# Two transformer layers: FP4 layer, then attention with routed top-two experts

A Trainium2 kernel in raw Bass, and a series of changes to it. Each change is traced through the code, then its result is given.

The kernel walks one list of steps: for each of eight rows it runs 64 attention steps ("o"), and in the last row it inserts expert-tile steps ("ye") after the steps named in `INSERT`. Each engine runs its own program: PE fills PSUM, the scalar engine does exponentials and roundings, the vector engine does maxima, residues, norms and tile copies, Pool does roots, residues and scatters, and SP loads and stores. Short PSUM results share four `ps_small` banks in the fixed order of `small_order`; `into` waits until the use four places earlier has been freed (`small_free`), and readers wait on `small_full`. Layer 0 of the next batch is threaded through a row by `L0_AT` on PE and the scalar engine and by the cuts of `L0_DVE` on the vector engine. The routed results are scattered to DRAM, gathered by Pool after the last tile, and added by `combine`.

## The inputs

The reference program's inputs, by name, type and shape:

~~~text
L0_attn_x: float32 [8, 512, 128]
L0_attn_W1q: float32 [128, 128]
L0_attn_b1q: float32 [128]
L0_attn_W2q: float32 [128, 128]
L0_attn_b2q: float32 [128]
L0_attn_W1k: float32 [128, 128]
L0_attn_b1k: float32 [128]
L0_attn_W2k: float32 [128, 128]
L0_attn_b2k: float32 [128]
L0_attn_W1v: float32 [128, 128]
L0_attn_b1v: float32 [128]
L0_attn_W2v: float32 [128, 128]
L0_attn_b2v: float32 [128]
L0_attn_ln_w: float32 [128]
L0_attn_ln_b: float32 [128]
L0_ffn_w_gate: float32 [352, 128]
L0_ffn_w_up: float32 [352, 128]
L0_ffn_w_down: float32 [128, 352]
L1_attn_Wq: float32 [128, 1024]
L1_attn_bq: float32 [1024]
L1_attn_Wk: float32 [128, 64]
L1_attn_bk: float32 [64]
L1_attn_Wv: float32 [128, 64]
L1_attn_bv: float32 [64]
L1_attn_Wo: float32 [1024, 128]
L1_attn_bo: float32 [128]
L1_ffn_Wg: float32 [128, 8]
L1_ffn_bg: float32 [8]
L1_ffn_W1: float32 [8, 128, 512]
L1_ffn_b1: float32 [8, 512]
L1_ffn_W2: float32 [8, 512, 128]
L1_ffn_b2: float32 [8, 128]
~~~

## The kernel

This version passes the check below. Parts that the changes do not touch are left out, as marked.

~~~python
from contextlib import ExitStack
import numpy as np
import concourse.bass as bass
from concourse import mybir
F32 = mybir.dt.float32
F32R = mybir.dt.float32r
U32 = mybir.dt.uint32
ALU = mybir.AluOpType
ACT = mybir.ActivationFunctionType
X = mybir.AxisListType.X
P = 128
EPS = 1e-5
BLOCK = 16
FP4_MAX = 6.0
MAGIC = 1.5 * 2.0 ** 23
class Ring:
    def __init__(self, banks, order):
        self.total, self.place = [0] * banks, {}
        for n, name in enumerate(order):
            assert name not in self.place, name
            self.place[name] = (n % banks, self.total[n % banks])
            self.total[n % banks] += 1
    def at(self, name):
        return self.place[name]
class Links:
    def __init__(self, engine, semaphore):
        self.engine, self.semaphore, self.count = engine, semaphore, 0
    def __call__(self, instruction):
        instruction.then_inc(self.semaphore, 1)
        self.count += 1
        self.engine.wait_ge(self.semaphore, self.count)
class Step:
    def __init__(self, kind, r, k, g=None, t=None, m=None):
        self.kind, self.r, self.k, self.g, self.t, self.m = kind, r, k, g, t, m
def two_layers(nc, a, out):
    NB, S, D = a["L0_attn_x"].shape
    TT = S // P
    I0 = a["L0_ffn_w_gate"].shape[0]
    DK = a["L1_attn_Wk"].shape[1]
    H = a["L1_attn_Wq"].shape[1] // DK
    E = a["L1_ffn_Wg"].shape[1]
    HID = a["L1_ffn_W1"].shape[2]
    HC = HID // P
    IC = -(-I0 // P)
    IW = [min(P, I0 - P * c) for c in range(IC)]
    NBI, NBD = I0 // BLOCK, D // BLOCK
    SCALE0 = 1.0 / float(np.sqrt(np.float32(D * 256)))
    SCALE1 = 1.0 / float(np.sqrt(DK))
    assert (D, DK, TT, HC, E) == (P, 64, 4, 4, 8) and H % 4 == 0
    TOKENS = NB * S
    TILES = 2 * TOKENS // S + E - 1
    ZONE = TOKENS
    SLOTS = E * ZONE + S
    ROW = P + 1
    LANDING = 1 + 2 * TOKENS + TILES * S
    ATT = H * TT
    PAIR = 2 * TT
    BEHIND = 2
    LAG = 3
    WIDE = 6
    PARTS = 4
    HEADS = 6
    LEAD = 3
    RAW = 3
    TILE = 32
    SMALL = 4
    OUTB = 2
    WT, XT, YT, YM, TO = 4, 2, 2, 3, 8
    INSERT = {15: 8, 23: 8, 31: 7}
    assert sum(INSERT.values()) == TILES
    FIRST_BEFORE = 45
    LAST_AFTER = ATT + 8
    DIRECT = 6
    LAST_NORM_AT = {6: ATT, 7: ATT + 3}
    LAST_WO_AT = [None, ATT, ATT + 4]
    WO_AT = [ATT - 10, ATT + 17]
    BO_AT = ATT - 8
    NORM_AT = [2 * PAIR * (p // 2) + 29 + 2 * (p % 2) for p in range(H // 2)]
    L0_AT = {1: -7, 2: -7, 3: -3, 4: -3, 5: 1, 6: 1, 13: 1, 14: 1, 7: 5, 8: 5, 9: 9, 10: 9, 15: 13, 16: 13, 17: 13,
             19: 17, 20: 17, 21: 25, 22: 25, 23: 33, 24: 33, 25: 37, 26: 37, 27: 41}
    L0_SLOTS = 29
    L0_DVE = [-14, -11, -11, -10, -8, -6, -5, -2, 2, 6, 14, 14, 15, 18, 19, 20, 21, 22, 23, 24, 26, 27, 29, 31,
              34, 34, 35, 38, 40, 42, 43, 44, 44]
    X_LOAD_AT = 45
    BEGIN_AT = {46: "xt", 48: "k", 50: "vg", 58: "rk"}
    GATE_EXP_AT = 51
    GATE_CUTS = [52, 53, 55, 56]
    SLOT_CUTS = [59, 60, 61]
    TABLE_CUTS = [61, 62, 62, 63]
    ROWS_AT, WEIGHTS_AT = 10, [1, 5, 10, 13]
    COMBINE_AT = [46 + 2 * n for n in range(NB)]
    SPLIT_STEPS = [6 + 3 * j for j in range(2 * E)]
    steps = [Step("pre", -1, k) for k in range(FIRST_BEFORE, ATT)]
    g_of, tile_at, count, tile = {}, {}, 0, 0
    for r in range(NB):
        for k in range(ATT):
            steps.append(Step("o", r, k, count))
            g_of[r, k] = count
            count += 1
            for _ in range(INSERT.get(k, 0) if r == NB - 1 else 0):
                tile_at[tile] = count // HC
                for m in range(HC):
                    steps.append(Step("ye", r, k, count, tile, m))
                    count += 1
                tile += 1
    LAST = count
    for k in range(ATT, LAST_AFTER):
        steps.append(Step("post", NB - 1, k, LAST + k - ATT))
    by_g = {st.g: st for st in steps if st.g is not None}
    tile_of = {i: t for t, i in tile_at.items()}
    def head_at(k):
        return 2 * (k // PAIR) + k % 2, k % PAIR // 2
    def last_step(gh):
        r, h = divmod(gh, H)
        return g_of[r, PAIR * (h // 2) + PAIR - 2 + h % 2]
    def y_of(st):
        return HC * st.t + st.m
    def behind(st, by):
        return by_g.get(st.g - by) if st.g is not None else None
    def block_end(st):
        past = behind(st, BEHIND)
        return past if past is not None and past.kind == "o" and past.k % 4 == 3 else None
    def pair_end(st, after):
        past = behind(st, BEHIND + after)
        if past is None or past.kind != "o" or past.k % PAIR != PAIR - 1:
            return None
        return past.r * (H // 2) + past.k // PAIR
    def direct(pair):
        return pair >= (NB - 1) * (H // 2) + DIRECT
    def tile_end(st):
        past = behind(st, LAG + 1)
        return past.t if past is not None and past.kind == "ye" and past.m == HC - 1 else None
    def tile_events(st):
        if st.g is None:
            return []
        here, c = divmod(st.g, TT)
        use, i = {0: ("tx", here + 1), 2: ("ty", here - 2)}.get(c, (None, None))
        return [(use, tile_of[i])] if i in tile_of else []
    def row_steps(st):
        if st.kind == "ye":
            return []
        return [(r, k) for r, k in ((st.r - 1, st.k + ATT), (st.r, st.k)) if 0 <= r and (k < ATT or r == NB - 1 or st.r > r)]
    def head_events(st):
        if st.kind not in ("pre", "o"):
            return []
        p, s = divmod(st.k, PAIR)
        gh, events = H * st.r + 2 * p, []
        ahead_ = gh + LEAD + s // TT
        if s % TT == 1 and 0 <= ahead_ + 1 < H * NB:
            events.append(("q", ahead_ + 1))
        if 0 <= ahead_ < H * NB:
            events.append(("mx", ahead_, s % TT))
        if s == TT + 1 and 0 <= gh + 2 < H * NB:
            events.append(("mt", (gh + 2) // 2))
        return events
    def split_head(st):
        if st.kind not in ("pre", "o") or st.k % TT != 2:
            return None
        gh = H * st.r + 2 * (st.k // PAIR) + LEAD + 1 + st.k % PAIR // TT
        return gh if 0 <= gh < H * NB else None
    def wo_at(r, part):
        if part == 0 or r < NB - 1:
            return WO_AT[part] if part < 2 else None
        return LAST_WO_AT[part]
    def norm_at(r):
        at_ = dict(enumerate(NORM_AT))
        if r == NB - 1:
            at_ = {**at_, **LAST_NORM_AT}
        return at_
    def project_events(st):
        return [("wo", r, part) for r, k in row_steps(st) for part in range(3) if k == wo_at(r, part)]
    def l0_events(st):
        if st.kind not in ("pre", "o"):
            return []
        return [("l0", n, s) for n, k in ((st.r + 1, st.k), (st.r + 2, st.k - ATT)) if 0 < n < NB
                for s, at in L0_AT.items() if at == k]
    def begin_events(st):
        if st.kind not in ("pre", "o") or st.r + 1 >= NB or st.k not in BEGIN_AT:
            return []
        return [(BEGIN_AT[st.k], st.r + 1)]
    def l0_uses(n, s):
        return {
            1: [("x0t", n)], 3: [("hq", n), ("hk", n), ("hv", n)], 5: [("qt", n), ("kt", n), ("v0", n)],
            7: [("s0", n, j) for j in range(TT)], 9: [("o0", n)], 13: [("xqt", n)],
            15: [("g0", n, i) for i in range(TT)],
            17: [("u0", n, 0)], 19: [("u0", n, 1), ("ht", n, 0)], 21: [("dn", n, 0), ("u0", n, 2), ("ht", n, 1)],
            23: [("dn", n, 1), ("u0", n, 3), ("ht", n, 2)], 25: [("dn", n, 2), ("ht", n, 3)], 27: [("dn", n, 3)],
        }.get(s, [])
    TURN_WEIGHT = {3: 0, 5: 1, 9: 2}
    def weight_uses(s):
        return [("wt", TURN_WEIGHT[s], c) for c in range(IC)] if s in TURN_WEIGHT else []
    small_order = [u for s in range(L0_SLOTS) for u in l0_uses(0, s) + weight_uses(s)]
    for st in steps:
        small_order += head_events(st) + tile_events(st) + project_events(st)
        small_order += [u for _, n, s in l0_events(st) for u in l0_uses(n, s)] + begin_events(st)
    ring = Ring(SMALL, small_order)
    out_place, out_uses = {}, [0] * OUTB
    for st in steps:
        names = []
        if st.kind == "o" and st.k % PAIR == TT - 1:
# ... lines 201 to 207 left out
    x_rows = nc.dram_tensor("x_rows", [SLOTS, ROW], F32, kind="Internal").ap()
    y_rows = nc.dram_tensor("y_rows", [LANDING, P], F32, kind="Internal").ap()
    w_rows = nc.dram_tensor("w_rows", [E, P, 4, HID], F32, kind="Internal").ap()
    scratch_s = nc.dram_tensor("sums_scratch", [2, 4, S], F32, kind="Internal").ap()
    scratch_r = nc.dram_tensor("inverse_scratch", [4, S], F32, kind="Internal").ap()
    ctx = ExitStack()
    with ctx:
        def sb(name, shape, dt=F32):
            return ctx.enter_context(nc.sbuf_tensor(name, shape, dt))
        def sem(name):
            return ctx.enter_context(nc.semaphore(name))
# ... lines 219 to 233 left out
        ARENA = 11
        at = nc.sbuf_base + (-nc.sbuf_base) % 64
        sb("arena", [P, ARENA * S + 32])
        def over(name, shape, slot, dt=F32):
            assert slot * S + int(np.prod(shape[1:])) <= ARENA * S + 32
            return nc.alloc_sbuf_tensor_at(name, shape, dt, offset=at + slot * S * 4)
# ... lines 240 to 295 left out
        bank = [ctx.enter_context(nc.psum_tensor(f"bank{i}", [P, S], F32)) for i in range(8)]
# ... lines 297 to 329 left out
        N_EARLY, N_SMALL, N_CONSTS = 14, 9, 11
        def copies(w):
            return [w[..., d, :] for d in range(2)]
# ... lines 333 to 337 left out
        def read_out(eng, name):
            i, n = ring.at(name)
            eng.wait_ge(small_free[i], n + 1)
        def filled(eng, name):
            i, n = ring.at(name)
            eng.wait_ge(small_full[i], n + 1)
            return ps_small[i], small_free[i]
        def emptied(eng, name):
            b, n = out_place[name]
            eng.wait_ge(out_free[b], n + 1)
        def landed(eng, t):
            eng.wait_ge(y_scattered[t % TO], TT * (t // TO + 1) * 16)
        block = ctx.enter_context(nc.Block())
        @block.sync
        def _(sp):
            def early(dst, src):
                sp.dma_start(dst, src).then_inc(w_l0, 16)
            def load_x(n):
                sp.dma_start(xin[:], a["L0_attn_x"][n].rearrange("(i p) d -> p i d", p=P)).then_inc(x_loaded, 16)
# ... lines 357 to 373 left out
            def stage_expert(j):
                e, second = divmod(j, 2)
                if j >= 4:
                    sp.wait_ge(expert_l, j - 4 + 1)
                src = a["L1_ffn_W2"][e].rearrange("(c p) f -> p c f", p=P) if second else a["L1_ffn_W1"][e]
                dst = stage[:, j % 4, :]
                sp.dma_start(dst.rearrange("p (c f) -> p c f", c=HC) if second else dst, src).then_inc(w_staged[j % 4], 16)
            def store_expert(e):
                sp.wait_ge(expert_l, 2 * e + 2)
                sp.dma_start(w_rows[e], w_t[:, e % WT, :, :].bitcast(F32)).then_inc(w_stored[e % WT], 16)
            def load_inverse(pair):
                sp.wait_ge(normed, max(pair - 1, 0))
                for b in range(2):
                    sp.dma_start(inv[DK * b:DK * b + DK, pair % 2, :], scratch_r[2 * (pair % 2) + b].partition_broadcast(DK))\
                      .then_inc(inv_loaded[pair % 2], 16)
# ... lines 389 to 414 left out
            def load_tile_weights(t):
                if t >= WT:
                    emptied(sp, ("y", t - WT))
                else:
                    sp.wait_ge(table_set, 1)
                ew = sp.value_load(tb_u[0:1, 1, t:t + 1], min_val=0, max_val=E - 1)
# ... lines 421 to 427 left out
            def load_tile_rows(t):
                if t == 0:
                    sp.wait_ge(scattered, 2 * TT * NB * 16)
                if t >= XT:
                    filled(sp, ("tx", t - XT))
                    sp.wait_ge(to_set, t - XT + 1)
                row = sp.value_load(tb_u[0:1, 0, t:t + 1], min_val=0, max_val=E * ZONE)
                sp.dma_start(x_m[:, t % XT, :, :], x_rows[bass.ds(row, S), :].rearrange("(p i) c -> p i c", p=P))\
                  .then_inc(xm_loaded[t % XT], 16)
            def store_out(n):
                if n < NB - 1:
                    sp.wait_ge(out_ready, n + 1)
                else:
                    read_out(sp, ("wo", n, 2))
                sp.dma_start(out[n].rearrange("(i p) d -> p i d", p=P), xres[:, n, :, :]).then_inc(stored, 16)
            for st in steps:
# ... lines 444 to 448 left out
                if st.kind == "o" and st.r == 0:
                    for j, k in enumerate(SPLIT_STEPS):
                        if st.k == k - 4:
                            stage_expert(j)
                        if st.k == k + 2 and j % 2:
                            store_expert(j // 2)
                if st.kind in ("o", "ye") and st.r == NB - 1:
# ... lines 456 to 460 left out
                    if st.kind == "o" and st.k == ROWS_AT:
                        for t in range(XT):
                            load_tile_rows(t)
                    here, c = divmod(st.g, TT)
                    if c == 2:
                        t = tile_of.get(here + 1, -1) + XT
                        if XT <= t < TILES:
                            load_tile_rows(t)
                    if c == 0:
                        t = tile_of.get(here - 2, -1) + WT
                        if WT <= t < TILES:
                            load_tile_weights(t)
# ... lines 473 to 479 left out
        def _(pool):
# ... lines 481 to 498 left out
            def root():
                roots[0] += 1
                pool.wait_ge(var_set, roots[0])
                pool.tensor_tensor(rs[:, 1, :], rs[:, 0, :], power[:], ALU.pow).then_inc(root_set, 1)
            root()
            pool.memset(every[:], 1.0).then_inc(consts, 1)
            pool.memset(ones[:], 1.0)
            pool.iota(tile_no[:], [[1, TILES]], 0, 0, allow_small_or_imprecise_dtypes=True).then_inc(consts, 1)
            pool.iota(zone_at[:], [[ZONE, E]], 0, 0, allow_small_or_imprecise_dtypes=True).then_inc(consts, 1)
            pool.iota(ahead[:, 0, :], [[ZONE, E]], 0, 0, allow_small_or_imprecise_dtypes=True).then_inc(consts, 1)
            pool.iota(spare[:], [[S, TILES], [1, TT]], 1 + 2 * TOKENS, TT, allow_small_or_imprecise_dtypes=True).then_inc(consts, 1)
            pool.memset(zeros[:], 0.0).then_inc(consts, 1)
            pool.wait_ge(split_h, 1)
            for hi, lo in zip(copies(wk_h), copies(wk_l)):
                pool.tensor_tensor(lo, stage_k, hi.bitcast(F32), ALU.subtract)
            pool.tensor_tensor(wvg_l[:], stage_vg, wvg_h[:].bitcast(F32), ALU.subtract)
            for n in range(2):
                pool.wait_ge(split_h, n + 2)
                src = raw[:, n, :].rearrange("p (h d) -> p h d", d=DK)
                for hi, lo in zip(copies(wq_h[:, 8 * n:8 * n + 8]), copies(wq_l[:, 8 * n:8 * n + 8])):
                    ins = pool.tensor_tensor(lo, src, hi.bitcast(F32), ALU.subtract)
                ins.then_inc(split_l, 1)
            def zero(n):
                if n == 0:
                    pool.wait_ge(consts, N_CONSTS)
                    pool.dma_start(x_rows[E * ZONE:, :].rearrange("(p i) c -> p (i c)", p=P), zeros[:]).then_inc(zeroed[0], 16)
                for e in range(E):
                    pool.dma_start(x_rows[ZONE * e + S * n:ZONE * e + S * (n + 1), :].rearrange("(p i) c -> p (i c)", p=P),
                                   zeros[:]).then_inc(zeroed[n % 2], 16)
            def scatter(n):
                for b in range(2):
                    if n or b:
                        pool.wait_ge(scattered, (2 * n + b) * TT * 16)
                    pool.iota(xr[:, :, P], [[2 * P, TT]], 1 + 2 * S * n + b, 2, allow_small_or_imprecise_dtypes=True)\
                        .then_inc(numbered, 1)
                    pool.wait_ge(numbered, 2 * n + b + 1)
                    if b == 0:
                        pool.wait_ge(zeroed[n % 2], ((n + 1) % 2 + E * (n // 2 + 1)) * 16)
                        pool.wait_ge(routed, n + 1)
                    for i in range(TT):
                        pool.indirect_dma_start(x_rows, bass.IndirectOffsetOnAxis(ap=slot_u[:, b, i:i + 1], axis=0),
                                                xr[:, i, :], None).then_inc(scattered, 16)
            root()
            root()
            zero(0)
            zero(1)
            root()
            scatter(0)
            for j in range(2 * E):
                if SPLIT_STEPS[j] in (24, 45):
                    root()
                e, second = divmod(j, 2)
                pool.wait_ge(expert_h, j + 1)
                hi, lo = (w_t[:, e % WT, 2 * second + d, :] for d in range(2))
                pool.tensor_tensor(lo, stage[:, j % 4, :], hi.bitcast(F32), ALU.subtract).then_inc(expert_l, 1)
            for n in range(1, NB):
                if n > 1:
                    root()
                    root()
                if n + 1 < NB:
                    zero(n + 1)
                    root()
                scatter(n)
            for t in range(TILES):
                read_out(pool, ("ty", t))
                pool.wait_ge(to_set, t + 1)
                for i in range(TT):
                    pool.indirect_dma_start(y_rows, bass.IndirectOffsetOnAxis(ap=to_u[:, t % TO, i:i + 1], axis=0),
                                            y_m[:, t % YM, i, :], None).then_inc(y_scattered[t % TO], 16)
            for t in range(TILES - TO, TILES):
                landed(pool, t)
            for n in range(NB):
                pool.dma_start(yab[:, n], y_rows[1 + 2 * S * n:1 + 2 * S * (n + 1), :]
                               .rearrange("(i p b) d -> p i b d", p=P, b=2)).then_inc(yab_loaded[n], 16)
        @block.scalar
        def _(act):
            def small(dst, src):
                act.dma_start(dst, src).then_inc(w_small, 16)
            small(stage_k, a["L1_attn_Wk"])
            small(stage_v, a["L1_attn_Wv"])
            small(stage_g, a["L1_ffn_Wg"])
            for t, w in ((bv_row, "L1_attn_bv"), (bg_row, "L1_ffn_bg"), (bo_row, "L1_attn_bo")):
                small(t[:], a[w].partition_broadcast(P))
            small(wo[:], a["L1_attn_Wo"].rearrange("(g p) f -> p g f", p=P))
            small(bq[:], a["L1_attn_bq"])
            small(bk[:], a["L1_attn_bk"])
            def drain(name, then):
                ps, free = filled(act, name)
                then(ps).then_inc(free, 1)
            def l0(n, s):
                if s == 2:
                    drain(("x0t", n), lambda ps: act.activation(x0t[:], ps[:], ACT.Identity))
                if s == 4:
                    for j, name in enumerate(("hq", "hk", "hv")):
                        drain((name, n), lambda ps: act.activation(hid0[:, j, :], ps[:], ACT.Gelu, bias=b0[:, j:j + 1]))
# ... lines 594 to 615 left out
                    def out_of(ps):
                        act.activation(hqt[:, i % 2, 0:IC - 1, :],
                                       ps[:, 0:(IC - 1) * P].rearrange("p (c t) -> p c t", c=IC - 1), ACT.Identity)
                        return act.activation(hqt[0:last, i % 2, IC - 1, :], ps[0:last, (IC - 1) * P:IC * P],
                                              ACT.Identity)
                    drain(("ht", n, i), out_of)
            def round_q(gh):
                ps, _ = filled(act, ("q", gh))
                if gh >= HEADS:
                    act.wait_ge(first_full, last_step(gh - HEADS) + 1)
                act.activation(q_hh[:, gh % HEADS, :], ps[:], ACT.Identity, bias=bq[:, gh % H:gh % H + 1])\
                   .then_inc(qh_done, 1)
            def copy_m(pair):
# ... lines 629 to 631 left out
                read_out(act, ("mt", pair))
                at_ = (2 * pair) % HEADS
                act.dma_start(q_lm[DK:DK + 1, at_:at_ + 2, :].bitcast(F32), mrow[:, pair % 2, :].bitcast(F32))\
                   .then_inc(m_loaded[pair % 2], 16)
            def begin(use, n):
                if use == "xt":
                    ps, _ = filled(act, ("xt", n))
                    act.activation(x_h[:, n % 2, :], ps[:], ACT.Identity).then_inc(xh_done, 1)
                if use == "k":
                    ps, _ = filled(act, ("k", n))
                    act.activation(k_hl[:, n % 2, :], ps[:], ACT.Identity, bias=bk[:, 0:1])
                    act.activation(k_h1[0:DK, n % 2, :], ps[0:DK, :], ACT.Identity, bias=bk[0:DK, 0:1]).then_inc(k_rounded, 1)
            def turned_weight(n):
                for c in range(IC):
                    ps, free = filled(act, ("wt", n, c))
                    if n < 2:
                        w, src = (wg0, wu0)[n][:, P * c:P * c + IW[c]], ps[:, 0:IW[c]]
                    else:
                        w, src = wd0[0:IW[c], c, :], ps[0:IW[c], 0:P]
                    act.activation(w, src, ACT.Identity).then_inc(free, 1)
            def split_expert(j):
                e, second = divmod(j, 2)
                act.wait_ge(w_staged[j % 4], (j // 4 + 1) * 16)
                if e >= WT:
                    act.wait_ge(w_stored[e % WT], e // WT * 16)
                act.activation(w_t[:, e % WT, 2 * second, :], stage[:, j % 4, :], ACT.Identity).then_inc(expert_h, 1)
# ... lines 658 to 675 left out
            for st in steps:
                if st.kind in ("o", "ye"):
# ... lines 678 to 681 left out
                    if st.kind == "o":
                        act.activation(wide[:, st.g % WIDE, :], ps, ACT.Exp, scale=SCALE1).then_inc(wide_full, 1)
                    else:
                        if st.m == 0:
                            act.wait_ge(wt_loaded[st.t % WT], 48 * (st.t // WT + 1))
# ... lines 687 to 694 left out
                for _, n, s in l0_events(st):
                    l0(n, s)
                for use, n in begin_events(st):
                    begin(use, n)
                if st.kind in ("pre", "o") and st.k == GATE_EXP_AT and st.r + 1 < NB:
                    act.wait_ge(logits_ready, st.r + 2)
                    act.activation(gp[:], gp[:], ACT.Exp).then_inc(gate_exp, 1)
                pair = pair_end(st, 1)
                if pair is not None:
                    act.wait_ge(second_done, last_step(2 * pair + 1) + 1)
                    act.wait_ge(normed, max(pair - RAW + 1, 0))
                    act.activation(raw[:, pair % RAW, :], ps_out[0][:], ACT.Identity).then_inc(out_free[0], 1)
                pair = pair_end(st, 2)
                if pair is not None and not direct(pair):
                    act.wait_ge(second_done, last_step(2 * pair + 1) + 1)
                    act.wait_ge(sums_stored[pair % 2], 16 * (pair // 2))
                    act.activation(sraw[:, pair % 2, :], ps_out[1][:], ACT.Identity).then_inc(out_free[1], 1)
                if st.kind == "o" and st.r == 0 and st.k in SPLIT_STEPS:
                    split_expert(SPLIT_STEPS.index(st.k))
        @block.vector
        def _(dve):
            link = Links(dve, dve_link)
            roots = [0]
            def fp4(src, dst, blocks, last, tags=(None, None, None)):
# ... lines 719 to 725 left out
                link(dve.tensor_scalar(inverse, inverse, 1.0 - 2.0 ** -22, None, ALU.mult))
                if tags[0] is not None:
                    yield tags[0]
                link(dve.tensor_tensor(v(t1[:, 0:n]), v(src), wide_(inverse), ALU.mult))
                link(dve.tensor_scalar(t2[:, 0:n].bitcast(U32), t1[:, 0:n].bitcast(U32), 0x7F800000, None,
                                       ALU.bitwise_and))
                if tags[1] is not None:
                    yield tags[1]
                link(dve.tensor_scalar(t2[:, 0:n], t2[:, 0:n], 1.0, 1.5 * 2.0 ** 22, ALU.max, ALU.mult))
                link(dve.tensor_tensor(t1[:, 0:n], t1[:, 0:n], t2[:, 0:n], ALU.add))
                link(dve.tensor_tensor(t1[:, 0:n], t1[:, 0:n], t2[:, 0:n], ALU.subtract))
                if tags[2] is not None:
                    yield tags[2]
                last(dve.tensor_tensor(v(dst), v(t1[:, 0:n]), wide_(scale), ALU.mult))
# ... lines 740 to 760 left out
            def full(name):
                return filled(dve, name)
            def l0(n):
                def wide_(t):
                    return t[:].unsqueeze(1).to_broadcast([P, TT, P])
# ... lines 766 to 796 left out
                def down(i):
                    ps, free = full(("dn", n, i))
                    x = xres[:, n, i, :] if i == TT - 1 else xin[:, i, :]
                    dve.tensor_tensor(x, x, ps[:, 0:P], ALU.add).then_inc(free, 1)
                def attended(tag):
                    yield tag
                    read_out(dve, ("o0", n))
                    yield from norm(v0, v0, link, tag)
                def gain():
                    link(dve.tensor_tensor(v0[:], v0[:], wide_(lnw_row), ALU.mult))
                    link(dve.tensor_tensor(v0[:], v0[:], wide_(lnb_row), ALU.add))
# ... lines 808 to 839 left out
            def lo_q(gh):
                h, i = gh % H, gh % HEADS
                dve.wait_ge(qh_done, gh + 1)
                ps, free = full(("q", gh))
                dve.scalar_tensor_tensor(q_lm[0:DK, i, :], ps[0:DK, :], bq[0:DK, h:h + 1],
                                         q_hh[0:DK, i, :].bitcast(F32), ALU.add, ALU.subtract).then_inc(free, 1)
            def maximum(gh, j):
                ps, free = full(("mx", gh, j))
                col = TT * (gh % 2) + j
                dve.tensor_reduce(mneg[:, (gh // 2) % 2, col:col + 1], ps[:], X, ALU.max, negate=True)\
                   .then_inc(free, 1)
            over_e = lambda t: t.unsqueeze(2).to_broadcast([P, TT, E])
            def begin(use, n):
                i = n % 2
                if use == "xt":
                    dve.wait_ge(xh_done, n + 1)
                    ps, free = full(("xt", n))
                    dve.tensor_tensor(x_l[:, i, :], ps[:], x_h[:, i, :].bitcast(F32), ALU.subtract).then_inc(free, 1)
                if use == "k":
                    dve.wait_ge(k_rounded, n + 1)
                    ps, free = full(("k", n))
                    dve.scalar_tensor_tensor(k_hl[DK:, i, :], ps[DK:, :], bk[DK:, 0:1],
                                             k_hl[DK:, i, :].bitcast(F32), ALU.add, ALU.subtract).then_inc(free, 1)
                if use == "vg":
                    ps, free = full(("vg", n))
                    both = ps[:, 0:TT * (DK + E)].rearrange("p (i d) -> p i d", i=TT)
# ... lines 866 to 899 left out
            def slots(n):
                ps, free = full(("rk", n))
                for i in range(TT):
                    at_ = n * TT + i
                    link(dve.tensor_tensor(ahead[:, at_ + 1, :], ahead[:, at_, :],
                                           ps[:, TT * E + E * i:TT * E + E * i + E], ALU.add))
                dve.tensor_tensor(slot[:], ahead[:, n * TT:n * TT + TT, :],
# ... lines 907 to 953 left out
            def tile_in(t):
                i = t % 2
                ps, free = full(("tx", t))
                dve.tensor_copy(xt_h[:, i, :], ps[:]).then_inc(tile_hi, 1)
                dve.wait_ge(tile_hi, t + 1)
# ... lines 959 to 964 left out
            def tile_turned(t):
                ps, free = full(("ty", t))
                if t >= YM:
                    landed(dve, t - YM)
                dve.tensor_copy(y_m[:, t % YM, :, :], ps[:].rearrange("p (i d) -> p i d", i=TT)).then_inc(free, 1)
            def tile_out(t):
                dve.wait_ge(second_done, HC * tile_at[t] + HC)
                if t >= YT:
                    filled(dve, ("ty", t - YT))
                dve.tensor_scalar(y_t[:, t % YT, :], ps_out[t % OUTB][:], b_t[:, t % WT, HC:HC + 1], None, ALU.add)\
                   .then_inc(out_free[t % OUTB], 1)
            held = Links(dve, resident)
            def keep(instruction):
                instruction.then_inc(resident, 1)
                held.count += 1
            def kept():
                dve.wait_ge(resident, held.count)
            def combine(n, b):
# ... lines 983 to 992 left out
                elif n < NB - 1:
                    last.then_inc(out_ready, 1)
                else:
                    keep(last)
            def row_end(r, k):
                for half in range(3):
                    if wo_at(r, half) is not None and k == wo_at(r, half) + 1:
                        ps, free = full(("wo", r, half))
                        if half == 2:
                            read_out(dve, ("wo", r, 1))
                        elif half or r == NB - 1:
                            kept()
                        ins = dve.tensor_tensor(xres[:, r, :, :], xres[:, r, :, :],
# ... lines 1006 to 1011 left out
                for p in range(1, H // 2, 2):
                    pair = r * (H // 2) + p
                    if k == PAIR * p + 16 and not direct(pair):
                        dve.wait_ge(sums_loaded, 16 * (pair // 2 + 1))
                        link(dve.tensor_tensor(sums[:, 0, :], sums[:, 0, :], sums[:, 1, :], ALU.add))
                        dve.reciprocal(sums[:, 0, :], sums[:, 0, :]).then_inc(inverted, 1)
                for p, at_ in norm_at(r).items():
                    if k == at_:
                        pair = r * (H // 2) + p
                        if direct(pair):
                            emptied(dve, ("ps", pair))
                            inverse = inv_d[:, p - DIRECT, :]
                        else:
                            dve.wait_ge(inv_loaded[pair % 2], (pair // 2 + 1) * 32)
                            inverse = inv[:, pair % 2, :]
# ... lines 1027 to 1030 left out
            def invert(pair):
                dve.wait_ge(second_done, last_step(2 * pair + 1) + 1)
                dve.reciprocal(inv_d[:, pair % (H // 2) - DIRECT, :], ps_out[1][:]).then_inc(out_free[1], 1)
# ... lines 1034 to 1037 left out
            for s in range(L0_SLOTS):
                while tag == s:
                    tag = next(cuts, None)
                for n in {0: (0, 1), 8: (2,)}.get(s, ()):
                    src, blocks = fp4_stages[n]
                    dve.wait_ge(w_fp4[n], (2, 2, 1)[n] * 16)
# ... lines 1044 to 1050 left out
            for st in steps:
                if split_head(st) is not None:
                    lo_q(split_head(st))
                if st.kind in ("pre", "o"):
                    for n, k in ((st.r + 1, st.k), (st.r + 2, st.k - ATT)):
                        for _ in range(L0_DVE.count(k) if 0 < n < NB else 0):
                            next(cuts[n], None)
                for event in head_events(st):
                    if event[0] == "mx":
                        maximum(event[1], event[2])
                for event, t in tile_events(st):
                    (tile_in if event == "tx" else tile_turned)(t)
                if st.kind == "ye":
                    y = y_of(st)
                    dve.wait_ge(wide_full, st.g + 1)
                    dve.tensor_tensor(part_l[:, y % PARTS, :], wide[:, st.g % WIDE, :],
                                      part_h[:, y % PARTS, :].bitcast(F32), ALU.subtract).then_inc(lo_done, 1)
                if tile_end(st) is not None:
                    tile_out(tile_end(st))
                pair = pair_end(st, 1)
                if pair is not None and direct(pair):
                    invert(pair)
                for r, k in row_steps(st):
                    row_end(r, k)
                for use, n in begin_events(st):
                    begin(use, n)
                if st.kind in ("pre", "o") and st.r + 1 < NB:
                    if st.k in GATE_CUTS:
# ... lines 1079 to 1090 left out
        def _(pe):
            def into(name, fill):
                i, n = ring.at(name)
                if n:
                    pe.wait_ge(small_free[i], n)
                fill(ps_small[i]).then_inc(small_full[i], 1)
            def three(ps, a_h, a_l, b_h, b_l, start=True, stop=True):
                pe.matmul(ps, a_h, b_h, start=start, stop=False)
                pe.matmul(ps, a_h, b_l, start=False, stop=False)
                return pe.matmul(ps, a_l, b_h, start=False, stop=stop)
            def turn(ps, tiles):
                for i in range(TT):
                    last = pe.transpose(ps[:, P * i:P * i + P], tiles(i), ident[:])
                return last
# ... lines 1105 to 1118 left out
                    def values(ps):
                        for i in range(TT):
                            last = pe.matmul(ps[:, P * i:P * i + P], hid0[:, 2, P * i:P * i + P], w0[:, 5, :],
                                             start=True, stop=True)
                        return last
# ... lines 1124 to 1149 left out
                    def down(ps):
                        for c in range(IC):
                            last = pe.matmul(ps[:, 0:P], hqt[0:IW[c], i % 2, c, :], wd0[0:IW[c], c, :],
                                             start=(c == 0), stop=(c == IC - 1))
                        return last
# ... lines 1155 to 1162 left out
                    def turn_h(ps):
                        for c in range(IC):
                            last = pe.transpose(ps[0:IW[c], P * c:P * c + P], sg[:, i, P * c:P * c + IW[c]], ident[:])
                        return last
                    into(("ht", n, i), turn_h)
            def twice(w):
                return w.rearrange("p t d -> p (t d)")
            def query(gh):
                n, h = divmod(gh, H)
                if h == 0:
                    read_out(pe, ("xt", n))
                into(("q", gh), lambda ps: three(ps[:], twice(wq_h[:, h]), twice(wq_l[:, h]),
                                                 x_h[:, n % 2, :], x_l[:, n % 2, :]))
# ... lines 1176 to 1182 left out
            def turn_maxima(pair):
                read_out(pe, ("mx", 2 * pair + 1, TT - 1))
                into(("mt", pair), lambda ps: pe.transpose(ps[0:2 * TT, 0:P], mneg[:, pair % 2, :], ident[:]))
            def by_token(n, w_h, w_l, cols):
                def fill(ps):
                    for i in range(TT):
                        t = slice(P * i, P * i + P)
                        last = three(ps[:, cols * i:cols * i + cols], x_h[:, n % 2, t], x_l[:, n % 2, t], w_h[:], w_l[:])
                    return last
                return fill
            def begin(use, n):
                if use == "xt":
                    pe.wait_ge(x1_done, n + 1)
                    into(("xt", n), lambda ps: turn(ps, lambda i: xr[:, i, 0:P]))
                if use == "k":
                    read_out(pe, ("xt", n))
                    into(("k", n), lambda ps: three(ps[:], twice(wk_h[:]), twice(wk_l[:]), x_h[:, n % 2, :], x_l[:, n % 2, :]))
                if use == "vg":
                    into(("vg", n), by_token(n, wvg_h, wvg_l, DK + E))
                if use == "rk":
                    pe.wait_ge(picked, n + 1)
                    def counts(ps):
                        flat = picked_t[:].rearrange("p i e -> p (i e)")
                        pe.matmul(ps[:, 0:TT * E], before[:], flat, start=True, stop=True)
                        return pe.matmul(ps[:, TT * E:2 * TT * E], every[:], flat, start=True, stop=True)
                    into(("rk", n), counts)
            def first(st):
# ... lines 1210 to 1212 left out
                if st.kind == "o":
# ... lines 1214 to 1220 left out
                    last = pe.matmul(ps, k_h1[0:DK + 1, n, t], q_lm[0:DK + 1, gh % HEADS, :], start=False, stop=True)
                else:
                    if st.m == 0:
                        read_out(pe, ("tx", st.t))
                        pe.wait_ge(wt_loaded[st.t % WT], 48 * (st.t // WT + 1))
                    hid = slice(P * st.m, P * st.m + P)
# ... lines 1227 to 1229 left out
            def values(st):
                n, half = st.r % 2, st.k % PAIR // TT
                pair = st.r * (H // 2) + st.k // PAIR
                if half == 0:
                    for name in (("pv", pair), ("ps", pair)):
                        b, uses = out_place[name]
                        if uses:
                            pe.wait_ge(out_free[b], uses)
                    if st.k == TT - 1:
                        read_out(pe, ("vg", st.r))
                pe.wait_ge(wide_full, st.g + 1)
                for c in range(2 * half, 2 * half + 2):
                    for b in range(2):
                        weights = wide[:, (st.g - 3 + 2 * (c % 2) + b) % WIDE, :]
                        for d in range(2):
                            rows = slice(DK * b + TILE * d, DK * b + TILE * d + TILE)
                            pe.matmul(ps_out[0][rows, :], v_w[:, n, c, TILE * d:TILE * d + TILE], weights,
                                      start=(c == 0), stop=(c == TT - 1))
                for c in range(2 * half, 2 * half + 2):
                    for b in range(2):
                        weights = wide[:, (st.g - 3 + 2 * (c % 2) + b) % WIDE, :]
                        if direct(pair):
                            for d in range(2):
                                rows = slice(DK * b + TILE * d, DK * b + TILE * d + TILE)
                                last = pe.matmul(ps_out[1][rows, :], ones[:], weights, start=(c == 0), stop=(c == TT - 1))
                        else:
                            rows = slice(DK * b + TILE * (c % 2), DK * b + TILE * (c % 2) + TILE)
                            last = pe.matmul(ps_out[1][rows, :], ones[:], weights, start=(half == 0), stop=(half == 1))
                        last.then_inc(second_done, 1)
# ... lines 1259 to 1271 left out
                def fill(ps):
                    for i in range(TT):
                        for g in range(pairs.start, pairs.stop):
                            last = pe.matmul(ps[:, P * i:P * i + P], on[:, g % (H // 4), P * i:P * i + P], wo[:, g, :],
                                             start=(g == pairs.start), stop=(g == pairs.stop - 1))
                    return last
                into(("wo", r, part), fill)
            def tile_rows(t):
                pe.wait_ge(xm_loaded[t % XT], 16 * (t // XT + 1))
                into(("tx", t), lambda ps: turn(ps, lambda i: x_m[:, t % XT, i, 0:P]))
            def tile_turn(t):
                emptied(pe, ("y", t))
                into(("ty", t), lambda ps: turn(ps, lambda i: y_t[:, t % YT, P * i:P * i + P]))
# ... lines 1285 to 1326 left out
_OUT = ((8, 512, 128), "float32")
def kernel(**inputs):
# ... lines 1329 to 1340 left out
    for name, x in laid.items():
        x = _np.ascontiguousarray(x)
        arrays[f"in_{name}"] = x
        args[name] = nc.dram_tensor(f"in_{name}", x.shape, _mybir.dt.from_np(x.dtype), kind="ExternalInput").ap()
    shape, dtype = _OUT
    out = nc.dram_tensor("out_0", shape, _mybir.dt.from_np(_np.dtype(dtype)), kind="ExternalOutput").ap()
# ... lines 1347 to 1350 left out
~~~

## The check

Each version is built for the chip and then run in the instruction-level simulator with its race detector on. The run must end, and the outputs must be finite and agree with the reference within bounds. A version can fail by a data race (a PSUM bank conflict among them), a semaphore race, a deadlock, NaN or inf, wrong values, a read of memory that it has not written, or a refusal by the build. The simulator fills memory that was never written with NaN and refuses most reads of bytes that still belong to an earlier tile.

## Change 1, to the kernel above

~~~diff
--- before.py
+++ after.py
@@ -66,7 +66,7 @@
     SMALL = 4
     OUTB = 2
     WT, XT, YT, YM, TO = 4, 2, 2, 3, 8
-    INSERT = {15: 8, 23: 8, 31: 7}
+    INSERT = {15: 6, 23: 6, 31: 6, 39: 5}
     assert sum(INSERT.values()) == TILES
     FIRST_BEFORE = 45
     LAST_AFTER = ATT + 8
@@ -131,11 +131,10 @@
         past = behind(st, LAG + 1)
         return past.t if past is not None and past.kind == "ye" and past.m == HC - 1 else None
     def tile_events(st):
-        if st.g is None:
+        if st.g is None or st.g % TT != 1:
             return []
-        here, c = divmod(st.g, TT)
-        use, i = {0: ("tx", here + 1), 2: ("ty", here - 2)}.get(c, (None, None))
-        return [(use, tile_of[i])] if i in tile_of else []
+        here = st.g // TT
+        return [(use, tile_of[i]) for use, i in (("tx", here + 1), ("ty", here - 2)) if i in tile_of]
     def row_steps(st):
         if st.kind == "ye":
             return []
~~~

The change spreads the tiles over four `INSERT` groups and moves the `tx` and `ty` events to the one step in four where `st.g % TT` is 1. Two things are to be checked: whether the last tile's `tile_turned` precedes every `combine` on the vector engine, and whether each use in such a step gets its `ps_small` bank without needing the next step's `lo_q`.

In blocks of four steps (`st.g // TT`) the last row starts at 112. Tiles 0 to 5 take blocks 116 to 121, tiles 6 to 11 take 124 to 129, and tiles 18 to 22 take 140 to 144. `ty` of tile 22 falls in block 146 at `st.g % TT == 1`, which is k = 45. `COMBINE_AT` starts at 46, so `tile_turned(22)` precedes every `combine`.

Step k = 21 lies in block 123. There `here - 2` is tile 5 and `here + 1` is tile 6, and `s` is 5. `small_order` takes `q` of head 121, `mx`, `mt`, `tx`, `ty`: five uses on `SMALL = 4` banks, so `ty` gets the bank of `q`. `round_q` takes `ps, _` and frees nothing; only `lo_q` increments that `small_free`, and `split_head` yields 121 at k = 22.

In step 21 the vector engine waits in `tile_turned` for `small_full` of `ty`. PE waits in `into` for `small_free` of `q`. `lo_q(121)` stands behind `tile_turned` in the vector engine's in-order program. Neither moves, and the scalar engine gets no `first` for step 22: deadlock.

Verdict: it deadlocks.

Result: the version deadlocked.

~~~text
DeadlockException: Deadlock detected!
simulate(): machine quiescent with 13 timeline(s) still parked — deadlock:
  Core 0: ACT waits for PE, PE waits for ACT.
  Core 0: ACT is stuck at I-5677 (EventSemaphore, just before kernel.py:682): first_full (Sem130) is 494 and must be >= 495. PE I-17995 (Matmult, kernel.py:1220) would add 1, but comes 18 instructions after I-17974, where PE is stuck; 109 more instructions would add to it.
  Core 0: PE is stuck at I-17974 (Matmult, kernel.py:1102): small_free3 (Sem129) is 239 and must be >= 240. ACT I-5959 (Activation, kernel.py:630) would add 1, but comes 200 instructions after I-5677, where ACT is stuck; 20 more instructions would add to it.
[cut]
~~~

## Change 2, to the kernel above

~~~diff
--- before.py
+++ after.py
@@ -131,11 +131,10 @@
         past = behind(st, LAG + 1)
         return past.t if past is not None and past.kind == "ye" and past.m == HC - 1 else None
     def tile_events(st):
-        if st.g is None:
+        if st.g is None or st.g % TT != 1:
             return []
-        here, c = divmod(st.g, TT)
-        use, i = {0: ("tx", here + 1), 2: ("ty", here - 2)}.get(c, (None, None))
-        return [(use, tile_of[i])] if i in tile_of else []
+        here = st.g // TT
+        return [(use, tile_of[i]) for use, i in (("tx", here + 1), ("ty", here - 2)) if i in tile_of]
     def row_steps(st):
         if st.kind == "ye":
             return []
@@ -146,12 +145,12 @@
         p, s = divmod(st.k, PAIR)
         gh, events = H * st.r + 2 * p, []
         ahead_ = gh + LEAD + s // TT
-        if s % TT == 1 and 0 <= ahead_ + 1 < H * NB:
-            events.append(("q", ahead_ + 1))
         if 0 <= ahead_ < H * NB:
             events.append(("mx", ahead_, s % TT))
         if s == TT + 1 and 0 <= gh + 2 < H * NB:
             events.append(("mt", (gh + 2) // 2))
+        if s % TT == 1 and 0 <= ahead_ + 1 < H * NB:
+            events.append(("q", ahead_ + 1))
         return events
     def split_head(st):
         if st.kind not in ("pre", "o") or st.k % TT != 2:
~~~

The change puts the `tx` and `ty` events at steps where `st.g % TT` is 1 and lists `q` after `mx` and `mt` in `head_events`. Two things are to be checked: whether the use that wraps onto the step's first `ps_small` bank finds it freed without the next step's `lo_q`, and whether layer-0 uses following `q` in `small_order` get their banks in time.

In the last row steps k = 21 and 29 lie two blocks after one group's last tile and one block before the next group, so each takes `tx` and `ty`. `s` is 5 there, and `small_order` holds `mx`, `mt`, `q`, `tx`, `ty`: five uses on `SMALL = 4` banks, with `ty` on the bank of `mx`. The vector engine runs `maximum` over `head_events(st)` before its loop over `tile_events(st)`, so that bank is free while `q` waits for `lo_q`. `tile_out` of the turned tile ran two steps earlier.

Every `L0_AT` step is 1 modulo 4, so layer-0 uses follow `q`. The number of head uses is unchanged, so they keep their banks and wrap onto `mx`, then `mt` where present, then `q`; at k = 13 `u0` 0 then wraps onto `g0` 0, as it did before the change. `maximum` frees the first. In the scalar loop no `copy_m` or `round_q` call follows `for _, n, s in l0_events(st)`. `lo_q` opens the vector engine's next step, and no `L0_DVE` entry equals an `L0_AT` step, so no layer-0 cut stands between. Row 7 has no layer-0 uses (`0 < n < NB`), so none joins the tile events.

Verdict: it passes the check.

Result: the version passed the check.

## Change 3, to the kernel above

~~~diff
--- before.py
+++ after.py
@@ -66,7 +66,7 @@
     SMALL = 4
     OUTB = 2
     WT, XT, YT, YM, TO = 4, 2, 2, 3, 8
-    INSERT = {15: 8, 23: 8, 31: 7}
+    INSERT = {15: 6, 23: 6, 31: 6, 39: 5}
     assert sum(INSERT.values()) == TILES
     FIRST_BEFORE = 45
     LAST_AFTER = ATT + 8
~~~

The change spreads the tiles over four `INSERT` groups instead of three, with the last five tiles after step 39 of the final row. Two things are to be checked: whether the last tile's `tile_turned` comes before the first `combine` in the vector engine's order, and whether `values` still finds its `wide` slots intact when inserted `ye` steps follow step 39.

The last five tiles take blocks 140 to 144; steps 40 to 43 are block 145 and 44 to 47 block 146. `ty` of tile 22 comes at `here - 2` = 144 and `c` = 2, which is k = 46, also `COMBINE_AT[0]`. Its bank is four uses back: `q`, `mx`, `mt` of step 45, then `mx`, `ty`. `lo_q(127)` frees the bank of `q` at the head of step 46, and `tile_out(22)` ran at k = 43. The vector loop calls `tile_turned` before `row_end` and all that follows, so it precedes the first `combine`.

Slots of `wide` go by `st.g % WIDE`, not by k. Step 39 is g = 559, and `values` reads g = 556 to 559, slots 4, 5, 0, 1. `block_end` names it at g = 561. The `ye` steps 560 and 561 use slots 2 and 3; slot 4 is next written for 562, from what `first` produces there. PE issues that after step 561, and the Trainium skill's page "TensorE: Matmul & The Clock Gate" states that matmuls complete in program order. The reads are over by then.

Verdict: it passes the check.

Result: the version passed the check.

## Change 4, on top of change 2

~~~diff
--- before.py
+++ after.py
@@ -66,7 +66,7 @@
     SMALL = 4
     OUTB = 2
     WT, XT, YT, YM, TO = 4, 2, 2, 3, 8
-    INSERT = {15: 8, 23: 8, 31: 7}
+    INSERT = {15: 6, 23: 6, 31: 6, 39: 5}
     assert sum(INSERT.values()) == TILES
     FIRST_BEFORE = 45
     LAST_AFTER = ATT + 8
@@ -79,7 +79,7 @@
     L0_AT = {1: -7, 2: -7, 3: -3, 4: -3, 5: 1, 6: 1, 13: 1, 14: 1, 7: 5, 8: 5, 9: 9, 10: 9, 15: 13, 16: 13, 17: 13,
              19: 17, 20: 17, 21: 25, 22: 25, 23: 33, 24: 33, 25: 37, 26: 37, 27: 41}
     L0_SLOTS = 29
-    L0_DVE = [-14, -11, -11, -10, -8, -6, -5, -2, 2, 6, 14, 14, 15, 18, 19, 20, 21, 22, 23, 24, 26, 27, 29, 31,
+    L0_DVE = [-14, -11, -11, -10, -8, -6, -5, -2, 2, 6, 14, 14, 15, 18, 19, 21, 22, 23, 24, 26, 28, 29, 31, 32,
               34, 34, 35, 38, 40, 42, 43, 44, 44]
     X_LOAD_AT = 45
     BEGIN_AT = {46: "xt", 48: "k", 50: "vg", 58: "rk"}
@@ -145,12 +145,12 @@
         p, s = divmod(st.k, PAIR)
         gh, events = H * st.r + 2 * p, []
         ahead_ = gh + LEAD + s // TT
+        if s % TT == 1 and 0 <= ahead_ + 1 < H * NB:
+            events.append(("q", ahead_ + 1))
         if 0 <= ahead_ < H * NB:
             events.append(("mx", ahead_, s % TT))
         if s == TT + 1 and 0 <= gh + 2 < H * NB:
             events.append(("mt", (gh + 2) // 2))
-        if s % TT == 1 and 0 <= ahead_ + 1 < H * NB:
-            events.append(("q", ahead_ + 1))
         return events
     def split_head(st):
         if st.kind not in ("pre", "o") or st.k % TT != 2:
~~~

The change spreads the tiles over four `INSERT` groups, shifts several `L0_DVE` steps, and lists `q` before `mx` and `mt` again in `head_events`. Two things are to be checked: whether the shifted `L0_DVE` cuts free their `ps_small` banks before later uses need them, and whether a step holding `q`, `mx`, `mt`, `tx` and `ty` can fill `ty` before `lo_q` runs.

Batch 1 of layer 0 starts in the "pre" steps and reaches the `L0_AT` step 25 in row 0. In step 25 PE fills `q`, `mx`, `dn` 0, `u0` 2 and `ht` 1; the `mx` of steps 26 and 27 follow. The `mx` of step 27 is four uses after `dn` 0 and takes its bank, which `down(0)` frees inside a cut. The vector engine takes a step's cuts before its `maximum`. The old list had two cuts between that fill and that `maximum`, at 26 and 27. These now stand at 28 and 29; the cut now at 26 is the one that stood at 24, ahead of the fill.

So in step 27 `maximum` waits for `small_full` of its `mx`. PE waits in `into` for `small_free` from `down(0)`. `down(0)` stands behind that `maximum` in the vector program. The scalar engine gets no `first` for step 28, never reaches `split_expert` of step 30, and Pool stays on `expert_h`: deadlock.

The second place fails too: at k = 21 of row 7 `ty` takes the bank of `q`, while `lo_q` follows `tile_turned`. Row 0 comes first.

Verdict: it deadlocks.

Result: the version deadlocked.

~~~text
DeadlockException: Deadlock detected!
simulate(): machine quiescent with 27 timeline(s) still parked — deadlock:
  core 0 I-11515: parked on DeviceAcquire { device: Engine { engine: PE, component: WAIT_STAGE }, role: OTHER, parts: DeviceParts { mask: 65535, mode: 0 } }
  core 0 I-11515: parked on SemWait { wait: SyncWait { sync_type: semaphore, id: 129, ant_name: Some("small_free3"), wait_mode: sem_ge_imm, wait_value: Some(29), wait_reg: None }, receive_overhead_ns: 29 }
  core 0 I-11517: parked on DeviceAcquire { device: Engine { engine: PE, component: WAIT_STAGE }, role: OTHER, parts: DeviceParts { mask: 65535, mode: 0 } }
  core 0 I-11518: parked on DeviceAcquire { device: Engine { engine: PE, component: WAIT_STAGE }, role: OTHER, parts: DeviceParts { mask: 65535, mode: 0 } }
[cut]
~~~
